# A change to a kernel

A Trainium2 kernel in raw Bass. Each change is traced through the code before it is run; then its result is given, and at the end why.

## The inputs

From the reference program:

~~~python
kernel_name = 'mk_prb_d4_jaxref_r8_0ba322'
~~~

The reference program's inputs, by name, type and shape:

~~~text
L0_attn_hidden_states: float32 [2, 512, 256]
L0_attn_Wq: float32 [256, 256]
L0_attn_bq: float32 [256]
L0_attn_Wk: float32 [256, 256]
L0_attn_bk: float32 [256]
L0_attn_Wv: float32 [256, 256]
L0_attn_bv: float32 [256]
L0_attn_Wo: float32 [256, 256]
L0_attn_bo: float32 [256]
L0_attn_truth_gate: float32 [1]
L0_attn_balance_gate: float32 [1]
L0_attn_order_gate: float32 [1]
L0_attn_justice_gate: float32 [1]
L0_attn_harmony_gate: float32 [1]
L0_ffn_w_gate: float32 [1024, 256]
L0_ffn_w_up: float32 [1024, 256]
L0_ffn_w_down: float32 [256, 1024]
L1_attn_Wq: float32 [256, 256]
L1_attn_Wk: float32 [256, 256]
L1_attn_Wv: float32 [256, 256]
L1_attn_Wo: float32 [256, 256]
L1_attn_Wg1: float32 [256, 16]
L1_attn_Wg2: float32 [16, 256]
L1_attn_norm_weight: float32 [256]
L1_ffn_gate_w: float32 [256, 8]
L1_ffn_w_gate: float32 [8, 256, 176]
L1_ffn_w_up: float32 [8, 256, 176]
L1_ffn_w_down: float32 [8, 176, 256]
L1_ffn_sw_gate: float32 [256, 352]
L1_ffn_sw_up: float32 [256, 352]
L1_ffn_sw_down: float32 [352, 256]
L2_attn_wq: float32 [256, 256]
L2_attn_wk: float32 [256, 64]
L2_attn_wv: float32 [256, 64]
L2_attn_wo: float32 [256, 256]
L2_ffn_router_weight: float32 [8, 256]
L2_ffn_router_bias: float32 [8]
L2_ffn_gate_up_proj: float32 [8, 256, 512]
L2_ffn_gate_up_proj_bias: float32 [8, 512]
L2_ffn_down_proj: float32 [8, 256, 256]
L2_ffn_down_proj_bias: float32 [8, 256]
L3_attn_memory: float32 [256, 128]
L3_attn_Wq: float32 [1024, 256]
L3_attn_Wk: float32 [1024, 128]
L3_attn_Wv: float32 [1024, 128]
L3_attn_Wo: float32 [256, 1024]
L3_attn_log_beta: float32 [8]
L3_attn_g_state: float32 [256]
L3_attn_b_state: float32 [256]
L3_attn_g_mem: float32 [128]
L3_attn_b_mem: float32 [128]
L3_ffn_gate_w: float32 [16, 256]
L3_ffn_expert_gate_up: float32 [16, 352, 256]
L3_ffn_expert_down: float32 [16, 256, 176]
L3_ffn_shared_gate_up: float32 [1408, 256]
L3_ffn_shared_down: float32 [256, 704]
L3_ffn_shared_gate_vec: float32 [1, 256]
~~~

## The kernel

This version passes the check below. Parts that the changes do not touch are left out, as marked.

~~~python
from contextlib import ExitStack
import concourse.bass as bass
from concourse import mybir
F32 = mybir.dt.float32
BF16 = mybir.dt.bfloat16
ALU = mybir.AluOpType
ACT = mybir.ActivationFunctionType
AX = mybir.AxisListType
P = 128
D = 256
KD = D // P
AREA = 17800
WAREA = 6144
B, S = 2, 512
TOK = B * S
NT = TOK // P
TPS = S // P
H, HD = 16, 16
GH = P // HD
NG = H // GH
VW = HD + 1
# ... lines 22 to 34 left out
def build(nc, a, out):
    with ExitStack() as ctx:
        def sb(name, shape, dt=F32):
            return ctx.enter_context(nc.sbuf_tensor(name, shape, dt))
# ... lines 39 to 42 left out
        def part(layer, shape, area=area, taken=taken, AREA=AREA):
            size = 1
            for k in shape[1:]:
                size *= k
            at = taken[layer]
            taken[layer] = at + size
            assert at + size <= AREA
            names = "abcd"[:len(shape) - 1]
            return area[:, at:at + size].rearrange(f"p ({' '.join(names)}) -> p {' '.join(names)}",
                                                   **dict(zip(names, shape[1:])))
        def wpart(layer, shape):
            return part(layer, shape, warea, wtaken, WAREA)
        def sem(name):
            return ctx.enter_context(nc.semaphore(name))
        bank = [ctx.enter_context(nc.psum_tensor(f"bank{i}", [P, 512], F32)) for i in range(8)]
        ident = sb("ident", [P, P])
        identb = sb("identb", [P, P], BF16)
        head_mask = sb("head_mask", [P, GH])
        causal = sb("causal", [P, P])
# ... lines 62 to 73 left out
        decay = wpart(0, [P, H, P])
        decay_q = sb("decay_q", [P, H])
        decay_k = sb("decay_k", [P, H])
        lam_chunk = sb("lam_chunk", [P, NG, P])
# ... lines 78 to 82 left out
        xnT = sb("xnT", [P, KD, TOK])
        xn = sb("xn", [P, 2, D])
        st6 = sb("st6", [P, NT, 6])
        mv = sb("mv", [P, NT, 2])
        rstd = sb("rstd", [P, NT])
# ... lines 88 to 99 stand in the diff
        probs = sb("probs", [P, NT, 16])
        comb = sb("comb", [P, NT, NE])
        combp = sb("combp", [P, NT, CR], BF16)
        combT = sb("combT", [CR, TOK], BF16)
# ... lines 104 to 116 left out
        phase_done = sem("phase_done")
        loaded = [sem(f"weights{n}_loaded") for n in range(4)]
        x_loaded = sem("x_loaded")
        phases = {}
        def barrier(eng):
            n = phases[eng.engine] = phases.get(eng.engine, 0) + 1
            eng.drain().then_inc(phase_done, 1)
            eng.wait_ge(phase_done, 4 * n)
        def mm(o, l, r, start=True, stop=True):
            return nc.tensor.matmul(o, l, r, start=start, stop=stop)
# ... lines 127 to 148 left out
        LS = {k: sem(k) for k in total(0)}
# ... lines 150 to 174 left out
        def scalar_norm(act, n):
            s, at = LS, AT[n]
            act.wait_ge(s["rstd_ready"], at["rstd_ready"] + 1)
            for t in range(NT):
                if t >= 2:
                    act.wait_ge(s["xn_T"], at["xn_T"] + t - 1)
                act.activation(xn[:, t % 2, :], x[:, t, :], ACT.Identity, bias=nmr[:, t:t + 1],
                               scale=rstd[:, t:t + 1]).then_inc(s["xn_ready"], 1)
        def tensor_norm(pe, n):
            s, at = LS, AT[n]
            for t in range(NT):
                pe.wait_ge(s["xn_ready"], at["xn_ready"] + t + 1)
                if t >= 2:
                    pe.wait_ge(s["xnT_ready"], at["xnT_ready"] + t - 1)
                for k in range(KD):
# ... lines 190 to 195 stand in the diff
            def turn(t):
                pe.wait_ge(s["qk_tok"], at["qk_tok"] + t + 1)
                if t >= 2:
                    pe.wait_ge(s["qk_copied"], at["qk_copied"] + t - 1)
                for c in range(4):
                    last = nc.tensor.transpose(bank[4 + t % 2][:, c * P:(c + 1) * P],
                                               tok[:, t % 2, c * P:(c + 1) * P], ident[:])
                last.then_inc(s["qk_T"], 1)
            for t in range(NT):
# ... lines 205 to 207 left out
                ts = slice(t * P, (t + 1) * P)
                for k in range(KD):
                    last = mm(bank[t % 2][:], xnT[:, k, ts], wqkv[n][:, k, 0:512], k == 0, k == KD - 1)
# ... lines 211 to 222 left out
        def vector_project(dve, n):
            s, at = LS, AT[n]
            for t in range(NT):
# ... lines 226 to 231 left out
                else:
                    src = qk[:]
                    if n == 1:
# ... lines 235 to 239 left out
                        src = tmp[:, 0, :]
                    sh = src.rearrange("p (h a e) -> p h a e", a=2, e=HD // 2)
                    oh = o.rearrange("p (h a e) -> p h a e", a=2, e=HD // 2)
                    mh = tmp[:, 1, :].rearrange("p (h a e) -> p h a e", a=2, e=HD // 2)
                    cs = [rope[:, n - 1, t % TPS, i, :].unsqueeze(1).to_broadcast([P, 2 * H, HD // 2]) for i in (0, 1)]
# ... lines 245 to 248 left out
                    dve.tensor_tensor(oh[:, :, 0, :], oh[:, :, 0, :], mh[:, :, 0, :], ALU.subtract)
                    dve.tensor_tensor(oh[:, :, 1, :], oh[:, :, 1, :], mh[:, :, 1, :], ALU.add)
                    dve.drain().then_inc(s["qk_tok"], 1)
                if n == 0:
# ... lines 253 to 259 stand in the diff
                                      tok[:, t % 2, D:].rearrange("p (h e) -> p h e", e=HD),
                                      decay_k[:].unsqueeze(2).to_broadcast([P, H, HD]), ALU.mult)
                dve.wait_ge(s["v_ready"], at["v_ready"] + t + 1)
                vb = bank[2 + t % 2]
# ... lines 264 to 287 stand in the diff
                    act.wait_ge(s["qk_ready"], at["qk_ready"] + t + 1)
                    if t >= 2:
                        act.wait_ge(s["qk_tok"], at["qk_tok"] + t - 1)
                    act.activation(th[:, t % 2, :], bank[t % 2][:], ACT.Tanh, scale=0.5).then_inc(silu_tanh, 1)
                    if t:
                        out_T(t - 1)
                else:
                    out_T(t)
# ... lines 296 to 302 stand in the diff
            s, at = LS, AT[n]
            for t in range(NT):
                if t >= 2:
                    pe.wait_ge(s["aoT_ready"], at["aoT_ready"] + t - 1)
                for k in range(KD):
                    last = nc.tensor.transpose(bank[t % 2][:, k * P:(k + 1) * P], ao[:, t, k * P:(k + 1) * P], ident[:])
# ... lines 309 to 312 left out
        def tensor_out_product(pe, n, t):
# ... lines 314 to 317 left out
            for k in range(KD):
                last = mm(bank[2 + t % 2][:, 0:D], aoT[:, k, t * P:(t + 1) * P], wo[n][:, k, :], k == 0, k == KD - 1)
            last.then_inc(s["o_ready"], 1)
        def scalar_out(act, n):
            s, at = LS, AT[n]
            for t in range(NT):
                act.wait_ge(s["ao_T"], at["ao_T"] + t + 1)
                act.activation(aoT[:, :, t * P:(t + 1) * P], bank[t % 2][:, 0:D].rearrange("p (k t) -> p k t", k=KD),
                               ACT.Copy).then_inc(s["aoT_ready"], 1)
        def vector_out(dve, n):
            s, at = LS, AT[n]
            if n == 0:
                dve.tensor_tensor(x[:], x[:], bo[:].unsqueeze(1).to_broadcast([P, NT, D]), ALU.add)
                dve.drain()
# ... lines 332 to 500 stand in the diff
        kn_ready = sem("kn_ready")
        row_ready = sem("row_ready")
        fac_ready = sem("fac_ready")
        gate_exp = sem("gate_exp")
        gates_ready = sem("gates_ready")
        order_ready = sem("order_ready")
        order_pos = sb("order_pos", [P, TPS])
        gt = sb("gt", [P, 16])
        def scalar_gates(act):
            act.wait_ge(loaded[0], LOADS[0])
            act.activation(gt[:, 0:5], gates[:], ACT.Exp, scale=-1.0).then_inc(gate_exp, 1)
            act.wait_ge(gates_ready, 1)
            act.activation(order_exp[:], order_pos[:], ACT.Exp, scale=gt[:, 7:8]).then_inc(order_ready, 1)
        def vector_gates(dve):
            dve.wait_ge(gate_exp, 1)
            dve.tensor_scalar(gt[:, 0:5], gt[:, 0:5], 1.0, None, ALU.add)
            dve.drain()
            dve.reciprocal(gt[:, 5:10], gt[:, 0:5])
            dve.drain()
            dve.tensor_scalar(cpair[:, 0, 1:2], gt[:, 8:9], -0.1 * HD ** -0.5, HD ** -0.5, ALU.mult, ALU.add)
            dve.memset(cpair[:, 0, 0:1], HD ** -0.5)
            dve.memset(cpair[:, 1, :], HD ** -0.5)
            dve.memset(half_neg[:], -0.5)
            dve.memset(half_pos[:], 0.5)
            dve.memset(comb[:], 0.0)
            dve.tensor_copy(identb[:], ident[:])
# ... lines 527 to 551 stand in the diff
            dve.drain()
            dve.tensor_tensor(rowu[:], rowu[:], lnz[:], ALU.subtract)
            dve.drain()
            dve.tensor_scalar(rowu[:], rowu[:], gt[:, 6:7], -0.1 / LN_S, ALU.mult, ALU.mult)
            dve.wait_ge(kn_ready, 1)
            dve.tensor_scalar(rowt[:], knorm[:], gt[:, 5:6], -0.01, ALU.mult, ALU.mult)
# ... lines 558 to 572 stand in the diff
            dve.tensor_tensor(rowt[:], rowc[:], lnz[:], ALU.subtract)
            dve.drain()
# ... lines 575 to 590 stand in the diff
        stmp = part(1, [P, NG, P])
        g1T = part(1, [P, TOK])[0:HD, :]
        gsig = part(1, [P, 2, D])
        ms = sb("ms", [P, NT, H])
        L1 = {k: sem(f"lin_{k}") for k in ("g1_ready", "g1_copied", "qx_ready", "qx_used", "sc_ready", "sc_masked",
                                            "own_ready", "own_read", "st_ready", "st_done", "gate_ready", "gate_th",
                                            "gate_read", "ms_ready", "ms_root")}
        def tensor_linear(pe):
            s = L1
            for c in range(2):
                for k in range(KD):
                    last = mm(bank[c][0:HD, :], wg1[:, k, :], xnT[:, k, c * 512:(c + 1) * 512], k == 0, k == KD - 1)
                last.then_inc(s["g1_ready"], 1)
            pe.wait_ge(s["g1_copied"], 2)
            for t in range(NT):
                first = t % TPS == 0
                ts = slice(t * P, (t + 1) * P)
                if t:
                    pe.wait_ge(s["gate_read"], t)
                mm(bank[7][:, 0:D], g1T[:, ts], wg2[:]).then_inc(s["gate_ready"], 1)
                for g in range(NG):
                    pe.wait_ge(s["qx_ready"], t * NG + g + 1)
# ... lines 613 to 619 stand in the diff
                    pe.wait_ge(s["own_read"], t)
# ... lines 621 to 638 stand in the diff
            for c in range(2):
                act.wait_ge(s["g1_ready"], c + 1)
                act.activation(g1T[:, c * 512:(c + 1) * 512], bank[c][0:HD, :], ACT.Copy).then_inc(s["g1_copied"], 1)
            for t in range(NT):
# ... lines 643 to 645 left out
                act.activation(gsig[:, t % 2, :], bank[7][:, 0:D], ACT.Tanh, scale=0.5).then_inc(s["gate_read"], 1)
        def vector_linear(dve):
            s = L1
            for t in range(NT):
                first = t % TPS == 0
                ts = slice(t * P, (t + 1) * P)
# ... lines 652 to 658 stand in the diff
                    dve.wait_ge(s["own_ready"], t)
                for g in range(NG):
                    dve.wait_ge(s["sc_ready"], t * NG + g + 1)
                    for c in range(2):
                        h = g * GH + 4 * c
# ... lines 664 to 667 left out
                new = bank[6][:, 0:D].rearrange("p (g e) -> p g e", g=NG)
                dve.tensor_tensor(stmp[:], new, own_block[:].unsqueeze(1).to_broadcast([P, NG, P]), ALU.mult)
                if first:
                    dve.drain()
                    dve.tensor_copy(state[:], stmp[:]).then_inc(s["st_done"], 1)
                else:
                    dve.tensor_tensor(state[:], state[:], lam_chunk[:], ALU.mult)
                    dve.drain()
                    dve.tensor_tensor(state[:], state[:], stmp[:], ALU.add).then_inc(s["st_done"], 1)
# ... lines 677 to 810 left out
        def sync_ffn(sp, n, first, count):
            s, at = LS, AT[n]
            base = sum(CHUNKS[:n])
            with sp.Fori(first, first + count) as p:
                sp.wait_ge(s["guA_used"], at["guA_used"] + p + 1)
                sp.dma_start(wgu[0][:], a["gu"][bass.ds(p * 2 + base, 1), :, :].rearrange("a p n -> (a p) n")).then_inc(s["guA_loaded"], 16)
                if n:
                    sp.dma_start(sel[0][:], a[f"sel{n}"][bass.ds(p * 2, 1), :, :].rearrange("a p n -> (a p) n")).then_inc(s["guA_loaded"], 16)
                sp.wait_ge(s["guB_used"], at["guB_used"] + p + 1)
                sp.dma_start(wgu[1][:], a["gu"][bass.ds(p * 2 + base + 1, 1), :, :].rearrange("a p n -> (a p) n")).then_inc(s["guB_loaded"], 16)
                if n:
                    sp.dma_start(sel[1][:], a[f"sel{n}"][bass.ds(p * 2 + 1, 1), :, :].rearrange("a p n -> (a p) n")).then_inc(s["guB_loaded"], 16)
                sp.wait_ge(s["down_used"], at["down_used"] + p + 1)
                sp.dma_start(wd[:], a["down"][bass.ds(p * 2 + base, 2), :, :].rearrange("a p n -> p a n")).then_inc(s["down_loaded"], 16)
# ... lines 825 to 829 left out
        def tensor_ffn_pair(pe, n, p):
            s, at = LS, AT[n]
            inc = 32 if n else 16
            def gate_up(u):
# ... lines 834 to 836 left out
                ts = slice(half * 512, half * 512 + 512)
# ... lines 838 to 870 left out
        def scalar_ffn_pair(act, n, p):
            s, at = LS, AT[n]
            for u in range(4):
                if n == 2:
                    act.wait_ge(s["gate_clipped"], at["gate_clipped"] + p * 4 + u + 1)
                    act.activation(th[:, u % 2, :], gl[:, u % 2, :], ACT.Tanh, scale=0.5 * 1.702).then_inc(s["tanh_ready"], 1)
                else:
                    act.wait_ge(s["gate_ready"], at["gate_ready"] + p * 4 + u + 1)
                    act.wait_ge(s["gate_used"], at["gate_used"] + p * 4 + u + 1)
                    act.activation(th[:, u % 2, :], bank[GB][:], ACT.Tanh, scale=0.5).then_inc(s["tanh_ready"], 1)
# ... lines 881 to 885 left out
        def vector_ffn_pair(dve, n, p):
            s, at = LS, AT[n]
            def unit(u):
                i = u % 2
                h = hT[:, u, :]
                if n == 2:
                    bias = [gu_bias[:, bass.ds(p * 2 + u % 2, 1), c:c + 1] for c in (0, 1)]
# ... lines 893 to 933 left out
        bias2_ready = sem("bias2_ready")
        bias2_added = sem("bias2_added")
        def tensor_bias2(pe):
            for t in range(NT):
# ... lines 938 to 940 left out
                mm(bank[t % 2][:, 0:D], cf[:, (t % 4) * P:(t % 4 + 1) * P], dbias[:]).then_inc(bias2_ready, 1)
# ... lines 942 to 972 left out
        N3 = {k: sem(f"mem_{k}") for k in ("stats", "rstd", "normed", "turned", "copied", "kv_ready", "kv_copied",
# ... lines 974 to 976 left out
        def scalar_norm3(act):
# ... lines 978 to 986 left out
            for m in range(2):
                act.activation(mem[:, m, :], mem[:, m, :], ACT.Identity, bias=nm3[:, NT + m:NT + m + 1],
                               scale=rs3[:, NT + m:NT + m + 1]).then_inc(N3["normed"], 1)
        def vector_norm3(dve):
# ... lines 991 to 1002 left out
            for t in range(NT):
                dve.wait_ge(N3["turned"], t + 1)
# ... lines 1005 to 1008 left out
            dve.wait_ge(N3["turned"], NT + 1)
# ... lines 1010 to 1029 left out
        def tensor_norm3(pe):
            for t in range(NT):
# ... lines 1032 to 1036 left out
                last.then_inc(N3["turned"], 1)
# ... lines 1038 to 1040 left out
            last.then_inc(N3["turned"], 1)
            pe.wait_ge(N3["copied"], NT + 1)
            for h in range(H3):
                if h >= 2:
                    pe.wait_ge(N3["kv_copied"], h - 1)
                mm(bank[4 + h % 2][:, 0:MEM], wk3[:, h * HD3:(h + 1) * HD3], memT[:]).then_inc(N3["kv_ready"], 1)
# ... lines 1047 to 1053 left out
        head3_ready = sem("mem_head_ready")
        head3_used = sem("mem_head_used")
# ... lines 1056 to 1091 left out
        def scalar_attention3(act, h):
            n = N3
            def take_xi(i, j):
                act.wait_ge(n["q_ready"], h * 8 + j + 1)
                act.activation(xi[i][:], bank[2 * i][:], ACT.Copy).then_inc(n["xi_ready"], 1)
            for i in range(2):
                take_xi(i, i)
            for st in range(STEPS3):
                for it in range(NEWTON + 1):
                    for i in range(2):
                        j = st * 2 + i
                        act.wait_ge(n["tau_ready"], h * 6 * (NEWTON + 1) + st * 2 * (NEWTON + 1) + it * 2 + i + 1)
                        for t in range(TPS):
                            if it < NEWTON:
                                act.activation(re3[:, i, t, :], sc3[i][:, t, :], ACT.Relu, bias=tau[:, i, t:t + 1],
                                               accum_out=s1[:, i, t:t + 1])
# ... lines 1108 to 1185 left out
        out_stored = sem("out_stored")
# ... lines 1187 to 1191 left out
        def _(sp):
            sp.dma_start(x[:], a["x"]).then_inc(x_loaded, 16)
            for n in range(4):
                if n == 3:
                    sp.wait_ge(phase_done, 4 * 13)
                for dst, name in loads[n]:
                    src = a[name]
                    if load_broadcast(name):
                        src = src.to_broadcast([P] + list(src.shape[1:]))
                    sp.dma_start(dst[:], src).then_inc(loaded[n], 16)
# ... lines 1202 to 1209 left out
        def ffn_loop(eng, pair, n, first=0, count=None):
# ... lines 1211 to 1298 left out
        def _(dve):
# ... lines 1300 to 1342 left out
            with dve.Fori(0, H3) as h:
# ... lines 1344 to 1348 left out
        def _(pool):
            pool.wait_ge(gates_ready, 1)
            for n in range(3):
                pool_norm(pool, n)
                barrier(pool)
                barrier(pool)
                if n == 0:
# ... lines 1356 to 1361 stand in the diff
                if n != 1:
                    barrier(pool)
# ... lines 1364 to 1406 left out
        for part in range(3):
# ... lines 1408 to 1412 left out
def kernel(**inputs):
# ... lines 1414 to 1421 left out
    def row(*names):
# ... lines 1423 to 1450 left out
    gu, bias = i["L2_ffn_gate_up_proj"], i["L2_ffn_gate_up_proj_bias"]
# ... lines 1452 to 1460 left out
    first = 0
    for n, (g, u, d, b) in enumerate(ffn):
        hidden, width = g.shape[1], CHUNKS[n] * P
        for at, w in ((0, g), (2 * P, u)):
# ... lines 1465 to 1482 left out
~~~

## The check

Each version is built for the chip and then run in the instruction-level simulator with its race detector on. The run must end, and the outputs must be finite and agree with the reference within bounds. A version can fail by a data race, a semaphore race, a deadlock, NaN or inf, wrong values, a read of memory that it has not written, or a refusal by the build. The simulator fills memory that was never written with NaN and refuses most reads of bytes that still belong to an earlier tile.

## Change 1, to the kernel above

~~~diff
--- before.py
+++ after.py
@@ -88,12 +88,12 @@
         nmr = sb("nmr", [P, NT])
         tok = sb("tok", [P, 2, 512])
         tmp = sb("tmp", [P, 2, 512])
-        qT = part(0, [P, NG, TOK])
-        kT = part(0, [P, NG, TOK])
-        v = part(0, [P, NT, H, VW])
+        qT = part(0, [P, B * NG, S])
+        kT = part(0, [P, B * NG, S])
+        v = part(0, [P, B * H + 2, TPS, VW])
         taken[1] = taken[0]
-        kdT = part(0, [P, NG, TOK])
-        raw = part(0, [P, NT, H, VW])
+        kdT = part(0, [P, B * NG, S])
+        raw = part(0, [P, B * H + 2, TPS, VW])
         ao = sb("ao", [P, NT, D])
         aoT = sb("aoT", [P, KD, TOK])
         logits = sb("logits", [P, NT, 16])
@@ -190,6 +190,15 @@
                     last = nc.tensor.transpose(bank[t % 2][:, k * P:(k + 1) * P], xn[:, t % 2, k * P:(k + 1) * P],
                                                ident[:])
                 last.then_inc(s["xn_T"], 1)
+        def heads_of(t):
+            b = t // TPS
+            return slice(b * H, (b + 1) * H)
+        def v_of(t, first=0, count=H):
+            at = 2 + t // TPS * H + first
+            return v[:, at:at + count, t % TPS, :]
+        def group_of(t):
+            b, c = t // TPS, t % TPS
+            return (slice(None), slice(b * NG, (b + 1) * NG), slice(c * P, (c + 1) * P))
         def tensor_project(pe, n):
             s, at = LS, AT[n]
             vw = wqkv[n].shape[2] - 512
@@ -253,7 +262,7 @@
                     dve.drain()
                     dve.tensor_tensor(tmp[:, 0, 0:D], tok[:, t % 2, D:], tok[:, t % 2, D:], ALU.mult)
                     dve.drain()
-                    dve.tensor_reduce(knorm[:, t, :], tmp[:, 0, 0:D].rearrange("p (h e) -> p h e", e=HD), AX.X, ALU.add)
+                    dve.tensor_reduce(knorm[:, heads_of(t), t % TPS], tmp[:, 0, 0:D].rearrange("p (h e) -> p h e", e=HD), AX.X, ALU.add)
                 if n == 1:
                     dve.drain()
                     dve.tensor_tensor(kd[:, t, :].rearrange("p (h e) -> p h e", e=HD),
@@ -264,24 +273,26 @@
                 if n == 0:
                     dve.tensor_tensor(tmp[:, 1, 0:D], vb[:, 0:D], bqkv[:, 512:], ALU.add)
                     dve.drain().then_inc(s["v_copied"], 1)
-                    dve.tensor_scalar(v[:, t, :, 0:HD], tmp[:, 1, 0:D].rearrange("p (h e) -> p h e", e=HD),
+                    dve.tensor_scalar(v_of(t)[:, :, 0:HD], tmp[:, 1, 0:D].rearrange("p (h e) -> p h e", e=HD),
                                       order_exp[:, t % TPS:t % TPS + 1], None, ALU.mult)
-                    dve.tensor_copy(v[:, t, :, HD], order_exp[:, t % TPS:t % TPS + 1].to_broadcast([P, H]))
+                    dve.tensor_copy(v_of(t)[:, :, HD], order_exp[:, t % TPS:t % TPS + 1].to_broadcast([P, H]))
                 elif n == 1:
-                    dve.tensor_copy(v[:, t, :, 0:HD], vb[:, 0:D].rearrange("p (h e) -> p h e", e=HD))
+                    dve.tensor_copy(v_of(t)[:, :, 0:HD], vb[:, 0:D].rearrange("p (h e) -> p h e", e=HD))
                     dve.tensor_copy(logits[:, t, 0:8], vb[:, D:D + 8]).then_inc(s["v_copied"], 1)
                 else:
-                    dve.tensor_copy(v[:, t, 0:4, 0:HD], vb[:, 0:64].rearrange("p (h e) -> p h e", e=HD))
+                    for r in range(4):
+                        dve.tensor_copy(v_of(t).rearrange("p (h r) e -> p h r e", r=4)[:, :, r, 0:HD],
+                                        vb[:, 0:64].rearrange("p (h e) -> p h e", e=HD))
                     dve.tensor_tensor(logits[:, t, 0:8], vb[:, D:D + 8], rbias[:], ALU.add).then_inc(s["v_copied"], 1)
             if n == 2:
-                dve.memset(v[:, :, 0:4, HD:VW], 1.0)
+                dve.memset(v[:, 2:, :, HD:VW], 1.0)
         def scalar_project(act, n):
             s, at = LS, AT[n]
             def out_T(t):
                 act.wait_ge(s["qk_T"], at["qk_T"] + t + 1)
                 src = bank[4 + t % 2][:].rearrange("p (q t) -> p q t", t=P)
-                act.activation(qT[:, :, t * P:(t + 1) * P], src[:, 0:NG, :], ACT.Copy)
-                act.activation(kT[:, :, t * P:(t + 1) * P], src[:, NG:, :], ACT.Copy)
+                act.activation(qT[group_of(t)], src[:, 0:NG, :], ACT.Copy)
+                act.activation(kT[group_of(t)], src[:, NG:, :], ACT.Copy)
                 act.drain().then_inc(s["qk_copied"], 1)
             for t in range(NT):
                 if n == 1:
@@ -296,7 +307,7 @@
             if n == 1:
                 out_T(NT - 1)
         silu_tanh = sem("silu_tanh")
-        knorm = sb("knorm", [P, NT, H])
+        knorm = sb("knorm", [P, B * H, TPS])
         kd = part(1, [P, NT, D])
         order_exp = sb("order_exp", [P, TPS])
         def tensor_out(pe, n):
@@ -332,169 +343,189 @@
             for t in range(NT):
                 dve.wait_ge(s["o_ready"], at["o_ready"] + t + 1)
                 dve.tensor_tensor(x[:, t, :], x[:, t, :], bank[2 + t % 2][:, 0:D], ALU.add).then_inc(s["o_added"], 1)
+        SB, FB, TB, OB = 0, 4, 6, 7
+        U = 2 * TPS
         qm = [part(0, [P, S]) for i in range(2)]
         eA = part(0, [P, 2, S])
         eP = [part(0, [P, S]) for i in range(2)]
         eT = [part(0, [P, S]) for i in range(2)]
-        row8 = sb("row8", [P, 3, 8])
-        nbias = sb("nbias", [P, 2, 2])
+        row8 = sb("row8", [P, 3, U])
+        nbias = sb("nbias", [P, 4, 2])
         cpair = sb("cpair", [P, 2, 2])
-        neg_max = sb("neg_max", [P, NT, H])
-        sum_exp = sb("sum_exp", [P, NT, H])
-        sum_es = sb("sum_es", [P, NT, H])
-        sum_diff = sb("sum_diff", [P, NT, H])
-        sum_s = sb("sum_s", [P, NT, H])
-        AS = {k: sem(k) for k in ("qm_ready", "score_ready", "diff_ready", "bias_ready",
-                                               "expP_ready", "scores_summed", "diff_read",
-                                               "mean_read", "turned", "eT_ready", "head_ready", "head_copied")}
-        UNITS = H * B * TPS
+        neg_max_all = sb("neg_max", [P, B * H + 2, TPS])
+        neg_max = neg_max_all[:, 2:, :]
+        sum_exp_all = sb("sum_exp", [P, B * H + 2, TPS])
+        sum_exp = sum_exp_all[:, 2:, :]
+        sum_es_all = sb("sum_es", [P, B * H + 2, TPS])
+        sum_es = sum_es_all[:, 2:, :]
+        sum_diff_all = sb("sum_diff", [P, B * H + 2, TPS])
+        sum_diff = sum_diff_all[:, 2:, :]
+        sum_s_all = sb("sum_s", [P, B * H + 2, TPS])
+        sum_s = sum_s_all[:, 2:, :]
+        AS = {k: sem(k) for k in ("qm_ready", "score_ready", "diff_ready", "bias_ready", "expP_ready",
+                                  "scores_summed", "diff_read", "mean_read", "turned", "eT_ready", "head_ready",
+                                  "head_copied")}
+        CREDIT = {"score_ready": 8, "diff_ready": 8, "expP_ready": 4, "scores_summed": 3, "diff_read": 2,
+                  "mean_read": 2, "turned": 1, "eT_ready": 1, "head_copied": 1}
+        TILES = H * B * TPS
         HEADS_AT = [dict.fromkeys(AS, 0), None,
-                    {k: H * B if k in ("qm_ready", "head_ready", "head_copied") else UNITS for k in AS}]
+                    dict.fromkeys(AS, TILES) | {"qm_ready": H * B, "head_ready": H * B + 1, "head_copied": H * B + 2,
+                                                "turned": TILES + 1, "eT_ready": TILES + 1}]
         def head_loops(eng, body):
-            with eng.Fori(0, B) as b:
-                with eng.Fori(0, NG) as g:
-                    with eng.Fori(0, GH // 2) as hp:
-                        body(b, g, hp, b * (NG * GH // 2) + g * (GH // 2) + hp)
+            with eng.Fori(0, B * NG) as bg:
+                with eng.Fori(0, GH // 2) as hp:
+                    body(bg, hp, bg * (GH // 2) + hp)
+        def head_credits(eng, n, names):
+            if n == 0:
+                for k in names:
+                    eng.drain().then_inc(AS[k], CREDIT[k])
         def tensor_heads(pe, n):
             s, at = AS, HEADS_AT[n]
-            def body(b, g, hp, i):
-                def score(u):
-                    hh, j = u // TPS, u % TPS
-                    if j == 0:
-                        pe.wait_ge(s["qm_ready"], at["qm_ready"] + i * 2 + hh + 1)
-                    w = S if n == 0 else (j + 1) * P
-                    q = qm[hh][:, j * P:(j + 1) * P]
-                    pe.wait_ge(s["expP_ready"], at["expP_ready"] + i * 8 + u + 1)
-                    if n == 0:
-                        pe.wait_ge(s["scores_summed"], at["scores_summed"] + i * 8 + u + 1)
-                    last = mm(bank[u % 2][:, 0:w], q, kT[:, bass.ds(g, 1), bass.ds(b * S, w)], True, n == 0)
-                    if n == 2:
-                        last = mm(bank[u % 2][:, j * P:w], ident[:], causal[:], False, True)
-                    last.then_inc(s["score_ready"], 1)
-                    if n == 0:
-                        pe.wait_ge(s["diff_read"], at["diff_read"] + i * 8 + u + 1)
-                        pe.wait_ge(s["mean_read"], at["mean_read"] + i * 8 + u + 1)
-                        last = mm(bank[2 + u % 2][:], q, kdT[:, bass.ds(g, 1), bass.ds(b * S, S)])
-                        last.then_inc(s["diff_ready"], 1)
-                def turn(u):
-                    j = u % TPS
-                    pe.wait_ge(s["expP_ready"], at["expP_ready"] + i * 8 + u + 3)
-                    pe.wait_ge(s["eT_ready"], at["eT_ready"] + i * 8 + u + 1)
-                    for c in range(TPS if n == 0 else j + 1):
-                        last = nc.tensor.transpose(bank[4 + u % 2][:, c * P:(c + 1) * P],
-                                                   eP[u % 2][:, c * P:(c + 1) * P], ident[:])
-                    last.then_inc(s["turned"], 1)
-                def weigh(u):
-                    hh, j = u // TPS, u % TPS
-                    pe.wait_ge(s["eT_ready"], at["eT_ready"] + i * 8 + u + 3)
-                    if j == 0:
-                        pe.wait_ge(s["head_copied"], at["head_copied"] + i * 2 + hh + 1)
-                    last_c = TPS - 1 if n == 0 else j
-                    for c in range(last_c + 1):
-                        head = g * GH + hp * 2 + hh if n == 0 else g * 2 + hp // 2
-                        last = mm(bank[6 + hh][:, j * VW:(j + 1) * VW], eT[u % 2][:, c * P:(c + 1) * P],
-                                  v[:, bass.ds(b * TPS + c, 1), bass.ds(head, 1), :], c == 0, c == last_c)
-                    if j == TPS - 1:
-                        last.then_inc(s["head_ready"], 1)
-                U = 2 * TPS
-                for u in range(U + 2):
-                    if u < U:
-                        score(u)
-                    if 1 <= u <= U:
-                        turn(u - 1)
-                    if u >= 2:
-                        weigh(u - 2)
+            head_credits(pe, n, ("score_ready", "diff_ready", "turned"))
+            def score(bg, i, u):
+                hh, j = u // TPS, u % TPS
+                if j == 0:
+                    pe.wait_ge(s["qm_ready"], at["qm_ready"] + i * 2 + hh + 1)
+                w = S if n == 0 else (j + 1) * P
+                q = qm[hh][:, j * P:(j + 1) * P]
+                pe.wait_ge(s["expP_ready"], at["expP_ready"] + i * U + u + 1)
+                if n == 0:
+                    pe.wait_ge(s["scores_summed"], at["scores_summed"] + i * U + u + 1)
+                last = mm(bank[SB + u % 4][:, 0:w], q, kT[:, bass.ds(bg, 1), 0:w], True, n == 0)
+                if n == 2:
+                    last = mm(bank[SB + u % 4][:, j * P:w], ident[:], causal[:], False, True)
+                last.then_inc(s["score_ready"], 1)
+                if n == 0:
+                    pe.wait_ge(s["diff_read"], at["diff_read"] + i * U + u + 1)
+                    pe.wait_ge(s["mean_read"], at["mean_read"] + i * U + u + 1)
+                    mm(bank[FB + u % 2][:], q, kdT[:, bass.ds(bg, 1), :]).then_inc(s["diff_ready"], 1)
+            def turn(i, u):
+                j = u % TPS
+                pe.wait_ge(s["expP_ready"], at["expP_ready"] + i * U + u + 5)
+                pe.wait_ge(s["eT_ready"], at["eT_ready"] + i * U + u + 2)
+                for c in range(TPS if n == 0 else j + 1):
+                    last = nc.tensor.transpose(bank[TB][:, c * P:(c + 1) * P], eP[u % 2][:, c * P:(c + 1) * P], ident[:])
+                last.then_inc(s["turned"], 1)
+            def weigh(i, u):
+                hh, j = u // TPS, u % TPS
+                pe.wait_ge(s["eT_ready"], at["eT_ready"] + i * U + u + 3)
+                if j == 0:
+                    pe.wait_ge(s["head_copied"], at["head_copied"] + i * 2 + hh + 2)
+                last_c = TPS - 1 if n == 0 else j
+                for c in range(last_c + 1):
+                    last = mm(bank[OB][:, j * VW:(j + 1) * VW], eT[u % 2][:, c * P:(c + 1) * P],
+                              v[:, bass.ds(i * 2 + hh + 2, 1), c, :], c == 0, c == last_c)
+                if j == TPS - 1:
+                    last.then_inc(s["head_ready"], 1)
+            def body(bg, hp, i):
+                for u in range(U):
+                    score(bg, i, u)
+                    turn(i, u - 1)
+                    weigh(i, u - 2)
+            pe.wait_ge(s["mean_read" if n == 0 else "head_copied"], at["mean_read" if n == 0 else "head_copied"] + 1)
             head_loops(pe, body)
+            end = B * H // 2
+            turn(end, -1)
+            weigh(end, -2)
+            weigh(end, -1)
+        def pool_heads(pool, n):
+            s, at = AS, HEADS_AT[n]
+            def body(bg, hp, i):
+                for hh in range(2):
+                    k = "diff_ready" if n == 0 else "score_ready"
+                    pool.wait_ge(s[k], at[k] + (i * 2 + hh) * TPS + TPS)
+                    pool.tensor_tensor(qm[hh], qT[:, bass.ds(bg, 1), :].rearrange("p a s -> p (a s)"),
+                                       head_mask[:, bass.ds(hp * 2 + hh, 1)].to_broadcast([P, S]), ALU.mult
+                                       ).then_inc(s["qm_ready"], 1)
+            head_loops(pool, body)
         def scalar_heads(act, n):
             s, at = AS, HEADS_AT[n]
-            if n == 0:
-                act.drain().then_inc(s["expP_ready"], 2)
-            if n == 0:
-                act.drain().then_inc(s["diff_read"], 2)
-            def body(b, g, hp, i):
-                for u in range(2 * TPS):
+            head_credits(act, n, ("expP_ready", "diff_read"))
+            def body(bg, hp, i):
+                for u in range(U):
                     hh, j = u // TPS, u % TPS
                     w = S if n == 0 else (j + 1) * P
-                    row = b * TPS + j
-                    head = g * GH + hp * 2 + hh
-                    act.wait_ge(s["bias_ready"], at["bias_ready"] + i * 8 + u + 1)
+                    row = (slice(None), bass.ds(i * 2 + hh + 2, 1), slice(j, j + 1))
+                    act.wait_ge(s["bias_ready"], at["bias_ready"] + i * U + u + 1)
                     if n == 0:
-                        act.activation(eA[:, u % 2, :], bank[u % 2][:], ACT.Exp, bias=nbias[:, u % 2, 0:1],
-                                       scale=HD ** -0.5,
-                                       accum_out=sum_exp[:, bass.ds(row, 1), bass.ds(head, 1)])
-                    act.wait_ge(s["turned"], at["turned"] + i * 8 + u + 1)
-                    act.activation(eP[u % 2][:, 0:w], bank[u % 2][:, 0:w], ACT.Exp, bias=nbias[:, u % 2, 1:2],
+                        act.wait_ge(s["scores_summed"], at["scores_summed"] + i * U + u + 3)
+                        act.activation(eA[:, u % 2, :], bank[SB + u % 4][:], ACT.Exp, bias=nbias[:, u % 4, 0:1],
+                                       scale=HD ** -0.5, accum_out=sum_exp_all[row])
+                    act.wait_ge(s["turned"], at["turned"] + i * U + u + 1)
+                    act.activation(eP[u % 2][:, 0:w], bank[SB + u % 4][:, 0:w], ACT.Exp, bias=nbias[:, u % 4, 1:2],
                                    scale=cpair[:, n // 2, 1:2]).then_inc(s["expP_ready"], 1)
                     if n == 0:
-                        act.wait_ge(s["mean_read"], at["mean_read"] + i * 8 + u + 3)
-                        act.activation(bank[2 + u % 2][:, 0:S - 1], bank[2 + u % 2][:, 0:S - 1], ACT.Abs,
-                                       accum_out=sum_diff[:, bass.ds(row, 1), bass.ds(head, 1)]).then_inc(s["diff_read"], 1)
+                        act.wait_ge(s["mean_read"], at["mean_read"] + i * U + u + 3)
+                        act.activation(bank[FB + u % 2][:, 0:S - 1], bank[FB + u % 2][:, 0:S - 1], ACT.Abs,
+                                       accum_out=sum_diff_all[row]).then_inc(s["diff_read"], 1)
             head_loops(act, body)
         def vector_heads(dve, n):
             s, at = AS, HEADS_AT[n]
-            if n == 0:
-                dve.drain().then_inc(s["scores_summed"], 2)
-                dve.drain().then_inc(s["mean_read"], 2)
-            if n == 0:
-                dve.drain().then_inc(s["head_copied"], 2)
-            if n == 0:
-                dve.drain().then_inc(s["eT_ready"], 2)
-            def body(b, g, hp, i):
-                def mask(hh):
-                    dve.tensor_scalar(qm[hh][:], qT[:, bass.ds(g, 1), bass.ds(b * S, S)],
-                                      head_mask[:, bass.ds(hp * 2 + hh, 1)], None, ALU.mult).then_inc(s["qm_ready"], 1)
-                def maximum(u):
-                    hh, j = u // TPS, u % TPS
-                    w = S if n == 0 else (j + 1) * P
-                    dve.wait_ge(s["score_ready"], at["score_ready"] + i * 8 + u + 1)
-                    dve.tensor_reduce(row8[:, 0, u:u + 1], bank[u % 2][:, 0:w], AX.X, ALU.max, negate=True)
-                    dve.drain()
-                    dve.tensor_tensor(nbias[:, u % 2, :], row8[:, 0, u:u + 1].to_broadcast([P, 2]),
-                                      cpair[:, n // 2, :], ALU.mult).then_inc(s["bias_ready"], 1)
+            for z in (eP[1], eT[0], eT[1], v[:, 0:2, :, :], bank[OB][:, 0:TPS * VW], bank[SB + 3][:], eA[:, 1, :],
+                      row8[:]):
+                dve.memset(z, 0.0)
+            head_credits(dve, n, ("head_copied", "eT_ready", "scores_summed", "mean_read"))
+            if n == 2:
+                dve.drain().then_inc(s["head_copied"], 1)
+            def maximum(i, u):
+                j = u % TPS
+                w = S if n == 0 else (j + 1) * P
+                dve.wait_ge(s["score_ready"], at["score_ready"] + i * U + u + 9)
+                dve.tensor_reduce(row8[:, 0, u:u + 1], bank[SB + u % 4][:, 0:w], AX.X, ALU.max, negate=True)
+                dve.drain()
+                dve.tensor_tensor(nbias[:, u % 4, :], row8[:, 0, u:u + 1].to_broadcast([P, 2]), cpair[:, n // 2, :],
+                                  ALU.mult).then_inc(s["bias_ready"], 1)
+                if n == 0:
+                    dve.wait_ge(s["diff_ready"], at["diff_ready"] + i * U + u + 9)
+                    dve.tensor_copy(row8[:, 2, u:u + 1], bank[FB + u % 2][:, S - 1:S]).then_inc(s["mean_read"], 1)
+            def entropy(i, u):
+                dve.wait_ge(s["expP_ready"], at["expP_ready"] + i * U + u + 5)
+                dve.tensor_tensor_reduce(eA[:, u % 2, :], eA[:, u % 2, :], bank[SB + u % 4][:], 1.0, 0.0, ALU.mult,
+                                         ALU.add, row8[:, 1, u % U:u % U + 1]).then_inc(s["scores_summed"], 1)
+            def copy_T(i, u):
+                j = u % TPS
+                w = S if n == 0 else (j + 1) * P
+                dve.wait_ge(s["turned"], at["turned"] + i * U + u + 3)
+                dve.tensor_copy(eT[u % 2][:, 0:w], bank[TB][:, 0:w]).then_inc(s["eT_ready"], 1)
+            def copy_head(i, hh):
+                dve.wait_ge(s["head_ready"], at["head_ready"] + i * 2 + hh + 2)
+                dve.tensor_copy(raw[:, bass.ds(i * 2 + hh + 2, 1), :, :],
+                                bank[OB][:, 0:TPS * VW].rearrange("p (o j e) -> p o j e", o=1, e=VW)
+                                ).then_inc(s["head_copied"], 1)
+            def keep(q, stat, i):
+                dve.tensor_copy(stat[:, bass.ds(i * 2 + 2, 2), :], row8[:, q, :].rearrange("p (h j) -> p h j", j=TPS))
+            def body(bg, hp, i):
+                for u in range(U):
+                    if u == 2:
+                        copy_head(i, -1)
+                    if u == TPS + 2:
+                        copy_head(i, 0)
+                    maximum(i, u)
                     if n == 0:
-                        dve.wait_ge(s["diff_ready"], at["diff_ready"] + i * 8 + u + 1)
-                        dve.tensor_copy(row8[:, 2, u:u + 1], bank[2 + u % 2][:, S - 1:S]).then_inc(s["mean_read"], 1)
-                def entropy(u):
-                    hh, j = u // TPS, u % TPS
-                    dve.wait_ge(s["expP_ready"], at["expP_ready"] + i * 8 + u + 3)
-                    dve.tensor_tensor_reduce(eA[:, u % 2, :], eA[:, u % 2, :], bank[u % 2][:], 1.0, 0.0, ALU.mult, ALU.add,
-                                             row8[:, 1, u:u + 1]
-                                             ).then_inc(s["scores_summed"], 1)
-                def copy_T(u):
-                    j = u % TPS
-                    w = S if n == 0 else (j + 1) * P
-                    dve.wait_ge(s["turned"], at["turned"] + i * 8 + u + 3)
-                    dve.tensor_copy(eT[u % 2][:, 0:w], bank[4 + u % 2][:, 0:w]).then_inc(s["eT_ready"], 1)
-                def copy_head(hh):
-                    dve.wait_ge(s["head_ready"], at["head_ready"] + i * 2 + hh + 1)
-                    dve.tensor_copy(raw[:, bass.ds(b * TPS, TPS), bass.ds(g * GH + hp * 2 + hh, 1), :],
-                                    bank[6 + hh][:, 0:TPS * VW].rearrange("p (j o e) -> p j o e", o=1, e=VW)
-                                    ).then_inc(s["head_copied"], 1)
-                for hh in range(2):
-                    mask(hh)
-                for u in range(2 * TPS + 2):
-                    if u < 2 * TPS:
-                        maximum(u)
-                    if n == 0 and 1 <= u <= 2 * TPS:
-                        entropy(u - 1)
-                    if 2 <= u:
-                        copy_T(u - 2)
-                    if u == TPS + 3:
-                        copy_head(0)
-                copy_head(1)
+                        entropy(i, u - 1)
+                    copy_T(i, u - 1)
+                    if n == 0 and u == 0:
+                        dve.drain()
+                        keep(1, sum_es_all, i - 1)
                 if n == 0:
                     dve.drain()
-                    for q, stat in enumerate((neg_max, sum_es, sum_s)):
-                        dve.tensor_copy(stat[:, bass.ds(b * TPS, TPS), bass.ds(g * GH + hp * 2, 2)],
-                                        row8[:, q, :].rearrange("p (h j) -> p j h", j=TPS))
+                    keep(0, neg_max_all, i)
+                    keep(2, sum_s_all, i)
+                    dve.drain()
+            head_loops(dve, body)
+            end = B * H // 2
             if n == 0:
-                dve.drain().then_inc(s["turned"], 2)
-            head_loops(dve, body)
-        rowc = sb("rowc", [P, NT, H])
-        rowt = sb("rowt", [P, NT, H])
-        rowu = sb("rowu", [P, NT, H])
-        lnz = sb("lnz", [P, NT, H])
-        rfac = sb("rfac", [P, NT, H])
+                entropy(end, -1)
+            copy_T(end, -1)
+            if n == 0:
+                dve.drain()
+                keep(1, sum_es_all, end - 1)
+            copy_head(end, -1)
+        rowc = sb("rowc", [P, B * H, TPS])
+        rowt = sb("rowt", [P, B * H, TPS])
+        rowu = sb("rowu", [P, B * H, TPS])
+        lnz = sb("lnz", [P, B * H, TPS])
+        rfac = sb("rfac", [P, B * H, TPS])
         half_pos = sb("half_pos", [P, NT * H])
         zeros = sb("zeros", [P, 1])
         lnz_ready = sem("lnz_ready")
@@ -527,25 +558,23 @@
             dve.drain().then_inc(gates_ready, 1)
             dve.wait_ge(order_ready, 1)
         def vector_diffs(dve):
-            for g in range(NG):
-                for b in range(B):
-                    o = b * S
-                    dve.tensor_tensor(kdT[:, g, o:o + S - 1], kT[:, g, o + 1:o + S], kT[:, g, o:o + S - 1], ALU.subtract)
-                    dve.tensor_reduce(kdT[:, g, o + S - 1:o + S], kT[:, g, o:o + S], AX.X, ALU.add)
+            for bg in range(B * NG):
+                dve.tensor_tensor(kdT[:, bg, 0:S - 1], kT[:, bg, 1:S], kT[:, bg, 0:S - 1], ALU.subtract)
+                dve.tensor_reduce(kdT[:, bg, S - 1:S], kT[:, bg, :], AX.X, ALU.add)
         def pool_rows(pool):
-            pool.tensor_tensor(knorm[:].rearrange("p t h -> p (t h)"), knorm[:].rearrange("p t h -> p (t h)"),
+            pool.tensor_tensor(knorm[:].rearrange("p h t -> p (h t)"), knorm[:].rearrange("p h t -> p (h t)"),
                                half_pos[:], ALU.pow).then_inc(kn_ready, 1)
         def scalar_rows(act):
-            act.activation(lnz[:], sum_exp[:], ACT.Ln).then_inc(lnz_ready, 1)
+            act.activation(lnz[:], sum_exp, ACT.Ln).then_inc(lnz_ready, 1)
             act.wait_ge(row_ready, 1)
             act.activation(rfac[:], rowt[:], ACT.Exp).then_inc(fac_ready, 1)
         def vector_rows(dve):
             isq = HD ** -0.5
-            dve.reciprocal(rowu[:], sum_exp[:])
-            dve.drain()
-            dve.tensor_tensor(rowu[:], rowu[:], sum_es[:], ALU.mult)
-            dve.drain()
-            dve.tensor_tensor(rowu[:], rowu[:], neg_max[:], ALU.add)
+            dve.reciprocal(rowu[:], sum_exp)
+            dve.drain()
+            dve.tensor_tensor(rowu[:], rowu[:], sum_es, ALU.mult)
+            dve.drain()
+            dve.tensor_tensor(rowu[:], rowu[:], neg_max, ALU.add)
             dve.wait_ge(lnz_ready, 1)
             dve.drain()
             dve.tensor_scalar(rowu[:], rowu[:], isq, None, ALU.mult)
@@ -558,15 +587,15 @@
             dve.drain()
             dve.tensor_tensor(rowc[:], rowu[:], rowt[:], ALU.add)
             dve.drain()
-            dve.tensor_scalar(rowu[:], sum_s[:], gt[:, 8:9], 0.1 * isq / S, ALU.mult, ALU.mult)
+            dve.tensor_scalar(rowu[:], sum_s, gt[:, 8:9], 0.1 * isq / S, ALU.mult, ALU.mult)
             dve.drain()
             dve.tensor_tensor(rowc[:], rowc[:], rowu[:], ALU.add)
             dve.drain()
-            dve.tensor_scalar(rowt[:], sum_diff[:], gt[:, 9:10], -0.1 * isq / (S - 1), ALU.mult, ALU.mult)
+            dve.tensor_scalar(rowt[:], sum_diff, gt[:, 9:10], -0.1 * isq / (S - 1), ALU.mult, ALU.mult)
             dve.drain()
             dve.tensor_tensor(rowc[:], rowc[:], rowt[:], ALU.add)
             dve.drain()
-            dve.tensor_scalar(rowu[:], neg_max[:], cpair[:, 0, 1:2], -1.0, ALU.mult, ALU.mult)
+            dve.tensor_scalar(rowu[:], neg_max, cpair[:, 0, 1:2], -1.0, ALU.mult, ALU.mult)
             dve.drain()
             dve.tensor_tensor(lnz[:], rowc[:], rowu[:], ALU.add)
             dve.drain()
@@ -575,16 +604,17 @@
             dve.tensor_tensor(rowt[:], rowt[:], rowu[:], ALU.add).then_inc(row_ready, 1)
             dve.wait_ge(fac_ready, 1)
             for t in range(NT):
-                dve.tensor_tensor(raw[:, t, :, :], raw[:, t, :, :], rfac[:, t, :].unsqueeze(2).to_broadcast([P, H, VW]),
-                                  ALU.mult)
+                r = raw[:, 2:, :, :][:, heads_of(t), t % TPS, :]
+                dve.tensor_tensor(r, r, rfac[:, heads_of(t), t % TPS].unsqueeze(2).to_broadcast([P, H, VW]), ALU.mult)
             dve.drain()
             vector_divide(dve)
         def vector_divide(dve):
-            dve.reciprocal(rowu[:], raw[:, :, :, HD])
-            dve.drain()
-            for t in range(NT):
-                dve.tensor_tensor(ao[:, t, :].rearrange("p (h e) -> p h e", e=HD), raw[:, t, :, 0:HD],
-                                  rowu[:, t, :].unsqueeze(2).to_broadcast([P, H, HD]), ALU.mult)
+            dve.reciprocal(rowu[:], raw[:, 2:, :, HD])
+            dve.drain()
+            for t in range(NT):
+                dve.tensor_tensor(ao[:, t, :].rearrange("p (h e) -> p h e", e=HD),
+                                  raw[:, 2:, :, :][:, heads_of(t), t % TPS, 0:HD],
+                                  rowu[:, heads_of(t), t % TPS].unsqueeze(2).to_broadcast([P, H, HD]), ALU.mult)
         qx = part(1, [P, 2, GH, P])
         sD = [part(1, [P, 4 * P]) for i in range(4)]
         state = part(1, [P, NG, P])
@@ -613,7 +643,7 @@
                     if t:
                         pe.wait_ge(s["sc_masked"], 2 * ((t - 1) * NG + g + 1))
                     for c in range(2):
-                        last = mm(bank[2 * g + c][:], kT[:, g, ts],
+                        last = mm(bank[2 * g + c][:], kT[group_of(t)][:, g, :],
                                   qx[:, g, 4 * c:4 * c + 4, :].rearrange("p h t -> p (h t)"))
                     last.then_inc(s["sc_ready"], 1)
                 if t:
@@ -621,18 +651,18 @@
                 if not first:
                     pe.wait_ge(s["st_done"], t)
                     for g in range(NG):
-                        mm(bank[5][:, g * P:(g + 1) * P], qT[:, g, ts], state[:, g, :])
+                        mm(bank[5][:, g * P:(g + 1) * P], qT[group_of(t)][:, g, :], state[:, g, :])
                 for g in range(NG):
                     pe.wait_ge(s["sc_masked"], 2 * (t * NG + g + 1))
                     for hh in range(GH):
                         h = g * GH + hh
                         last = mm(bank[4][:, h * HD:(h + 1) * HD], sD[2 * g + hh // 4][:, (hh % 4) * P:(hh % 4 + 1) * P],
-                                  v[:, t, h, 0:HD])
+                                  v_of(t, h, 1)[:, 0, 0:HD])
                 last.then_inc(s["own_ready"], 1)
                 if t:
                     pe.wait_ge(s["st_done"], t)
                 for g in range(NG):
-                    last = mm(bank[6][:, g * P:(g + 1) * P], kd[:, t, g * P:(g + 1) * P], v[:, t, g * GH:(g + 1) * GH, 0:HD])
+                    last = mm(bank[6][:, g * P:(g + 1) * P], kd[:, t, g * P:(g + 1) * P], v_of(t, g * GH, GH)[:, :, 0:HD])
                 last.then_inc(s["st_ready"], 1)
         def scalar_linear(act):
             s = L1
@@ -652,7 +682,7 @@
                 for g in range(NG):
                     if t:
                         dve.wait_ge(s["sc_ready"], (t - 1) * NG + g + 1)
-                    dve.tensor_tensor(qx[:, g, :, :], qT[:, g, ts].unsqueeze(1).to_broadcast([P, GH, P]),
+                    dve.tensor_tensor(qx[:, g, :, :], qT[group_of(t)][:, g, :].unsqueeze(1).to_broadcast([P, GH, P]),
                                       head_mask[:].unsqueeze(2).to_broadcast([P, GH, P]), ALU.mult
                                       ).then_inc(s["qx_ready"], 1)
                 if t:
@@ -1356,6 +1386,8 @@
                     barrier(pool)
                 if n == 1:
                     pool_linear(pool)
+                else:
+                    pool_heads(pool, n)
                 barrier(pool)
                 if n == 0:
                     pool_rows(pool)
~~~

### Trace

1. Hunks in order.
 - qT, kT, kdT become [P,4,512]. v and raw become [P,34,4,17], with two leading pad rows.
 - `heads_of`, `v_of` and `group_of` are new index helpers.
 - The knorm, v, qT and kT writes are re-indexed. In project 2 the four kv heads are each written four times.
 - knorm becomes [P,32,4].
 - The heads section is rewritten as one pipeline that crosses iterations. Scores use banks 0-3, diffs 4-5, transposes 6, output 7. nbias has four slots. The credits and the last entry of `HEADS_AT` change, and masking moves to the Pool engine.
 - Row arithmetic, divide and linear attention are re-indexed.
 - Pool runs `pool_heads` for n = 0 and 2.

2. Space. Layer 0 holds 3·2048 + 2·2312 + 8·512 = 14864 words from the printed parts, against 17800. Layer 1 starts after v at 6408. With kd, qx, sD, state, stmp, g1T and gsig it reaches 14600. The five padded stats grow by 32 bytes per partition each. Nothing printed reaches the `assert`.

3. Do the head indices agree? `i = bg*4+hp` and bg = b·2+g, so i·2+hh = b·16+g·8+hp·2+hh. `v_of` starts at 2+b·16, and weigh reads row i·2+hh+2. The last real row is 15·2+1+2 = 33 of 34. In project 2, "(h r)" with r=4 puts kv head h at query heads 4h..4h+3, which equals the old `g * 2 + hp // 2`. The ones column covers `v[:, 2:, :, HD:VW]`. Row, divide and linear code use the same `heads_of` and `group_of` order, so layouts agree.

4. First trip of PE: score(0), turn(-1), weigh(-2). Are those dummy operands written? turn(-1) reads eP[1]; weigh(-2) and weigh(-1) have hh=-1, read eT[0], eT[1] and v row 1, and write bank 7 columns j=2,3. DVE memsets eP[1], both eT, v rows 0:2 and all 68 columns of bank 7. PE first waits mean_read ≥ 1 at n=0, whose credit is a drain after the memsets. For n=2 it waits head_copied ≥ 34+1; n=0 leaves 1+32+1 = 34, and the extra drain makes 35. That wait covers both passes.

5. Score banks. score(u) waits expP_ready ≥ u+1. With credit 4, eP(k) brings the count to k+5, so eP(u-4) has finished. scores_summed has credit 3 and entropy(-1) adds one, so entropy(k) gives k+5 and the same wait means entropy(u-4). score(3) waits for 4, hence after entropy(-1) has read the zeroed bank 3. ACT's `scores_summed ... u + 3` at u=1 also needs 4, protecting eA[1]; at u=2 it needs entropy(0). nbias[u%4] is rewritten only after score(u), which follows eP(u-4).

6. Diff banks: credits of 2 make diff_read ≥ u+1 and mean_read ≥ u+1 mean tile u-2. ACT's Abs waits mean_read ≥ u+3, which is DVE's copy of tile u. PE, DVE and ACT therefore take bank 4+u%2 in turn. The Trainium skill makes any two engines on one PSUM bank and quadrant collide, even two readers. On score banks DVE's maximum precedes ACT through bias_ready, and entropy(u) waits expP_ready ≥ u+5, the end of ACT's second read.

7. Transpose bank 6 is now single. turn(u) waits eT_ready ≥ u+2; copy_T(k) makes k+3, so copy_T(u-1) is done. copy_T(u) waits turned ≥ u+3, exactly turn(u). eP[u%2] is overwritten at turned ≥ u+1, turn(u-2). Can copy_T(u) overwrite eT while weigh(u-2) reads? PE issues weigh(u-2) in step u and turn(u) in step u+1. The Trainium skill states that matmuls start and complete in program order, and a transpose is a matmul, so the wait on turn(u) orders it.

8. Output bank 7 is single too. weigh(0) waits head_copied ≥ 2: credit 1 plus copy_head(0,-1). That copy waits head_ready ≥ 1, from weigh(-1). weigh(4) needs 3, copy_head(0,0), which waits head_ready ≥ 2 from weigh(3). Each column group closes before the next opens, so `first_mm` clearing the bank's bits loses no sum.

9. Does the single bank deadlock? DVE step 2 starts with copy_head(0,-1), needing PE step 1's weigh(-1). That needs turn(0), eP(0) and copy_T(-1), all available from DVE steps 0 and 1 up to maximum(0). DVE step 1's copy_T(0) likewise needs only turn(0), issued before weigh(-1). PE then runs score(2) and turn(1), and weigh(0) meets the copy. At u=6 copy_head(0,0) needs weigh(3) from PE step 5. That in turn needs copy_T(3), from DVE step 4. ACT tile u needs turn(u-2) and entropy(u-2), both from earlier steps. No cycle appears.

10. Pool. Its waits at i=0 are 4 and 8, met by the PE credit of 8. At i=1, hh=0 it needs 12, four diffs done, so qm[0] has had its last read; hh=1 needs 16. For n=2 score_ready has base 128 plus the standing 8. PE is the sole incrementer of both counters, and score and diff order follows PE completion. Operands are SBUF only: `qT`, `head_mask` broadcast, qm, so GpSimd may run them.

11. Tail and second pass. PE's turn(end,-1), weigh(end,-2) and weigh(end,-1) finish tile 127. turned totals 1+128+1 = 130 = 129+1, and eT_ready is the same. head_ready totals 33, equal to its base. qm_ready totals 32. copy_head(end,-1) waits 33 and writes row 33. A middle trip at i=7 has turn(-1) waiting expP_ready ≥ 60 = tile 55's eP, as intended.

12. Deferred sums. Could row8[1] be overwritten before it is kept? entropy(i,-1) writes slot 7, a drain follows, then `keep(1, sum_es_all, i - 1)` writes rows 2i and 2i+1. entropy(0) comes later on the same engine, behind the drain inside maximum(i,1). At i=0 the pad rows take zeros; the end writes rows 32 and 33. neg_max and sum_s are kept between two drains. Readers skip the pads through `[:, 2:, :]`.

13. Barriers: `pool_heads` sits where `pool_linear` does, after the n=0 extra barrier. The main lists of PE, ACT and DVE are left out, so their order cannot be read. No printed line adds or removes a barrier.

14. Operand forms: PSUM writes by DVE memset are float32; matmul right sides keep inner contiguous runs of 17 or 16. Negative offsets such as `i - 1` end at start 0 or more. Nothing illegal shows.

15. Weighing: no fault was found. The riskiest access is the dummy first trip through eT, v pads and bank 7, closed by `pe.wait_ge(s["mean_read" if n == 0 else "head_copied"], ...)`. The next riskiest is the single bank 7, closed by head_copied +2. The forecast is a pass, with residual doubt over dynamic-index arithmetic and the omitted lists.

Verdict before the run: it passes the check (chance of passing: 80 in 100).

### Result

The version passed the check.

## Why change 1 passed

A near version failed with a data race:

~~~text
RaceCondition: Single-core race (core 0)
READ(row8) without proper synchronization with prior op WRITE(row8) which is DVE instruction #101, but this READ is only synchronized with DVE instructions through #98.
Prior Instruction I-3760 : DVE TENSOR_TENSOR_REDUCE wait:S[expP_ready]>=R[DVE_tmp_3757] out=[dt.float32@area_set+12304:[[17800, 128], [1, 512]], dt.float32@row8_set+15:[[24, 128], [1, 1]]] in=[dt.float32@area_set+12304:[[17800, 128], [1, 512]], dt.float32@bank3_set:[[512, 128], [1, 512]], 0, 1] isa_opcode=174 verify=True op_name=TENSOR_TENSOR_REDUCE rd1_en=True subdim=0 shape=CustomDveShape.TTSS imm2=0.0 row=1 perf_max=0 stateful=False 
[cut]
~~~

From that version to this one:

~~~diff
--- before.py
+++ after.py
@@ -370,5 +370,5 @@
         TILES = H * B * TPS
         HEADS_AT = [dict.fromkeys(AS, 0), None,
-                    dict.fromkeys(AS, TILES) | {"qm_ready": H * B, "head_ready": H * B + 1, "head_copied": H * B + 1,
+                    dict.fromkeys(AS, TILES) | {"qm_ready": H * B, "head_ready": H * B + 1, "head_copied": H * B + 2,
                                                 "turned": TILES + 1, "eT_ready": TILES + 1}]
         def head_loops(eng, body):
@@ -467,5 +467,5 @@
             head_credits(dve, n, ("head_copied", "eT_ready", "scores_summed", "mean_read"))
             if n == 2:
-                dve.drain()
+                dve.drain().then_inc(s["head_copied"], 1)
             def maximum(i, u):
                 j = u % TPS
@@ -506,4 +506,5 @@
                     copy_T(i, u - 1)
                     if n == 0 and u == 0:
+                        dve.drain()
                         keep(1, sum_es_all, i - 1)
                 if n == 0:
~~~

The place that broke in the near version is the deferred entropy sum. At `u == 0` with `n == 0`, DVE runs `entropy(i, u - 1)`, whose accumulator output goes to `row8[:, 1, 7:8]`, then `copy_T(i, u - 1)`, then `keep(1, sum_es_all, i - 1)`, which reads all of `row8[:, 1, :]`. Nothing but program order joined the write to the read in the near version.

Its message fits. The write is DVE instruction #101, a TENSOR_TENSOR_REDUCE to `row8_set+15`, that is 1·8 + 7, with bank 3 and `area_set+12304`, which is `eA[:, 1, :]`. The later READ(row8) is ordered only through #98. The message, as cut, does not print the reader; among the printed lines only `keep(1, ...)` reads that column, and the `keep` after the loop already follows a drain.

The passing version adds `dve.drain()` directly before that `keep`. Its other two changed lines only raise the `head_copied` base and count for n = 2, which this message does not concern. `copy_T` stands between the two and waits on `turned`, a PE count that says nothing about the entropy write.

The rule, from the message: a DVE read of what an earlier DVE instruction wrote needs synchronization, even on one engine. The Trainium skill agrees that a same-engine read-after-write on DVE is not safe by program order alone, and says that AWS's compiler treats one as needing a semaphore. It also reports that one intervening DVE operation removed the stale reads it measured, and `copy_T` is one, so harm on a chip is unclear (not run).

The trace in hindsight. The forecast was right. Step 12 decided it: "entropy(i,-1) writes slot 7, a drain follows" is the line that the near version lacked, though the final weighing ranked the dummy trip and bank 7 higher.

Step 9 is false in "DVE steps 0 and 1 up to maximum(0)": `maximum(i, u)` at u = 0 stands in step 0, and `copy_T(-1)` follows it there, so step 0 suffices. Step 14 is false in "matmul right sides keep inner contiguous runs of 17 or 16": the score and diff right sides, `kT` and `kdT`, run 128 to 512.

Step 13 rested on left-out engine lists; the pass settles that doubt and the one over dynamic indices, in the simulator only.

To carry over. When a pipelined loop moves a statistic's last write to just before the copy that keeps it, check for a drain or wait on that same engine between the two; a wait on another engine's counter in between does not order them unless that counter follows the write.
